# A change to a kernel

A Trainium2 kernel in raw Bass. Each change is traced through the code before it is run; then its result is given, and at the end why.

## The inputs

The reference program's inputs, by name, type and shape:

~~~text
x: float32 [8, 512, 256]
ctx_1024: float32 [8, 64, 256]
mask_BxSxS2_ff1: float32 [8, 512, 64]
L0_xattn_WQ: float32 [256, 256]
L0_xattn_bQ: float32 [256]
L0_xattn_WK: float32 [256, 256]
L0_xattn_bK: float32 [256]
L0_xattn_WV: float32 [256, 256]
L0_xattn_bV: float32 [256]
L0_xattn_Wp: float32 [256, 256]
L0_xattn_bp: float32 [256]
L0_ffn_W1: float32 [256, 1024]
L0_ffn_b1: float32 [1024]
L0_ffn_W2: float32 [1024, 256]
L0_ffn_b2: float32 [256]
L0_ffn_ln_gamma: float32 [256]
L0_ffn_ln_beta: float32 [256]
L0_ffn_Wr: float32 [256, 8]
L0_ffn_br: float32 [8]
~~~

## The kernel

This version passes the check below. Parts that the changes do not touch are left out, as marked.

~~~python
from contextlib import ExitStack
import concourse.bass as bass
from concourse import mybir
ALU = mybir.AluOpType
ACT = mybir.ActivationFunctionType
AX = mybir.AxisListType
F32 = mybir.dt.float32
F32R = mybir.dt.float32r
BF16 = mybir.dt.bfloat16
U16 = mybir.dt.uint16
U32 = mybir.dt.uint32
P = 128
# ... lines 13 to 15 left out
BITS = (15, 16)
# ... lines 17 to 19 left out
        self.handle, self.per = handle, per
    def at(self, batch, count=None):
        return (batch + 1) * self.per + (self.per if count is None else count)
def build_program(nc, x, ctx_in, mask, WQ, bQ, WK, bK, WV, bV, Wp, bp,
                  W1, b1, W2, b2, gamma, beta, Wr, br, out):
    B, S, D = x.shape
    CT = ctx_in.shape[1]
    F = W1.shape[1]
    E = Wr.shape[1]
    H = 16
    DK = D // H
    NT = S // P
    DC = D // P
    FC = F // P
    HH = H // 2
    R = S // H
    C = S // R
    CC = C // NT
# ... lines 38 to 43 stand in the diff
        return n - k + 1 if top else k
    SEARCH_N = [D * F, D * F, D * F, D * F, F, F, D, D]
    RANKS = [rank(n, s % 2 == 0) for s, n in enumerate(SEARCH_N)]
    NS = len(RANKS)
    WN = D * F // P
    ctx = ExitStack()
    def sb(name, shape, dt=F32):
        return ctx.enter_context(nc.sbuf_tensor(name, shape, dt))
    def sig(name, per=1):
        s = Signal(ctx.enter_context(nc.semaphore(name)), per)
        signals.append(s)
        return s
# ... lines 56 to 66 stand in the diff
        n = 1
        for d in shape:
# ... lines 69 to 74 left out
    region_a = sb("region_a", [P, 6 * H * CT])
    region_b = sb("region_b", [P, 2 * WN])
    region_c = [sb(f"region_c_{n}", [P, 4 * S], F32R) for n in ("hi", "lo")]
    region_d = [sb(f"region_d_{n}", [P, DC * S], F32R) for n in ("hi", "lo")]
# ... lines 79 to 91 left out
    kT = [view(r, DC * B * CT, DC, B * CT) for r in region_c]
# ... lines 93 to 100 left out
    wqp = [sb(f"wqp_{n}", [P, 2, DC, D], F32R) for n in ("hi", "lo")]
    bq = sb("bq", [P, DC])
    rows = sb("rows", [P, 3, D])
    bkb, bvb, bpb = (rows[:, n, :] for n in range(3))
    w1s = [sb(f"w1_{n}", [P, DC * F], F32R) for n in ("hi", "lo")]
    w2s = [sb(f"w2_{n}", [P, FC * D], F32R) for n in ("hi", "lo")]
    bias = sb("bias", [P, 2, FC + DC])
# ... lines 108 to 115 left out
    key = sb("key", [P, 4, WN], U16)
    skey = sb("skey", [P, 4, FC], U16)
    ind = [sb(f"ind{n}", [P, WN], BF16) for n in range(4)]
    sind = sb("sind", [P, 4, FC])
    sabs = sb("sabs", [P, FC + DC])
    ranks = sb("ranks", [P, NS])
    prefix = sb("prefix", [P, NS])
    cand = sb("cand", [P, NS])
    low = ps_m[:, 1, 2 * NS:3 * NS]
    lgr = ps_m[:, 0, 512 - NT * E:512].rearrange("p (t e) -> p t e", e=E)
# ... lines 126 to 131 stand in the diff
    thr = sb("thr", [P, NS, 2], U16)
    xa = sb("xa", [P, NT, D])
    x2 = sb("x2", [P, NT, D])
    mk = sb("mk", [P, NT, CT])
# ... lines 136 to 143 left out
    carry = sb("carry", [P, 1])
    tick = sb("tick", [P, 1])
# ... lines 146 to 153 stand in the diff
    on = sb("on", [P, NT, D])
    x2s = [sb(f"x2s_{n}", [P, DC, S], F32R) for n in ("hi", "lo")]
# ... lines 156 to 162 left out
    ld_w4 = [sem(f"ld_w{n}") for n in "qkvp"]
    ld_bq = sem("ld_bq")
    ld_route = sem("ld_route")
    ld_row = [sem(f"ld_row_{n}") for n in ("bk", "bv", "bp")]
    ld_ctx = sem("ld_ctx")
    ld_w = [sem(f"ld_w{n}") for n in "12"]
    ld_b = sem("ld_b12")
    ld_b2row = sem("ld_b2row")
    ld_again = [sem(f"ld_again_{n}") for n in range(2)]
    consts_ready = sem("consts_ready")
    eye_ready = sem("eye_ready")
    proj_hi = [sem(f"proj_hi_{n}") for n in "qkvp"]
    proj_lo = [sem(f"proj_lo_{n}") for n in "qkvp"]
    ctx_turned = sem("ctx_turned")
    ctx_hi = sem("ctx_hi")
    ctx_lo = sem("ctx_lo")
    kv_product = sem("kv_product")
# ... lines 180 to 186 stand in the diff
    kh_out = sem("kh_out")
    w_hi = sem("w_hi")
    w_lo = sem("w_lo")
    route_w = sem("route_w")
    route_sum = sem("route_sum")
    route_ready = sem("route_ready")
    key_ready = sem("key_ready")
    state_ready = sem("state_ready")
    key_mark = sem("key_mark")
    thr_ready = sem("thr_ready")
    tier_step = sem("tier_step")
    pw_ready = sem("pw_ready")
# ... lines 199 to 208 stand in the diff
    cand_step = sig("cand_step")
    low_step = sig("low_step")
    half_step = sig("half_step")
    x_in = sig("x_in", 16)
    xr_in = sig("xr_in", 16 * CC)
# ... lines 214 to 216 left out
    k_in = sig("k_in", 16 * HH)
    q_out = sig("q_out", 2 * 16 * DC)
    q_in = sig("q_in", 2 * 16)
    ln = [dict(stats=sig(f"ln{n}_stats", NT), mean=sig(f"ln{n}_mean", NT), var=sig(f"ln{n}_var", 2),
               rstd=sig(f"ln{n}_rstd"), shift=sig(f"ln{n}_shift"), xhat=sig(f"ln{n}_xhat", NT)) for n in range(2)]
# ... lines 222 to 227 left out
    s_product = sig("s_product", NT * DC)
    s_masked = sig("s_masked", NT * DC)
# ... lines 230 to 238 left out
    oT_hi = sig("oT_hi")
    oT_lo = sig("oT_lo")
    a_product = sig("a_product", 2)
    xr_biased = sig("xr_biased")
    x2_ready = sig("x2_ready", 2)
    x2_turned = sig("x2_turned")
    x2T_ready = sig("x2T_ready")
# ... lines 246 to 266 left out
    def three(eng, out_ap, a, b, first=True, last=True):
        eng.matmul(out_ap, a[0], b[0], start=first, stop=False)
        eng.matmul(out_ap, a[0], b[1], start=False, stop=False)
        return eng.matmul(out_ap, a[1], b[0], start=False, stop=last)
    def wait(eng, signal, batch, count=None):
        value = signal.at(batch, count)
        if not (isinstance(value, int) and value <= 0):
            eng.wait_ge(signal.handle, value)
# ... lines 275 to 281 left out
    def step_of(i, rnd):
        return AHEAD + 4 * i if rnd == 0 else BITS[0] - 1 + 4 * (i - TURN)
    def pipeline(eng, body, last_expert):
        body(0, 0, first=True)
        with eng.Fori(1, TURN) as i:
            body(i, 0)
        body(TURN, 1, turn=True)
# ... lines 289 to 295 left out
    def _(sp):
        def load_x(b):
            wait(sp, xT_turned, b - 1)
            sp.dma_start(xa[:], by_token(x[b])).then_inc(x_in.handle, 16)
        def load_residual(b):
            wait(sp, ln[1]["xhat"], b - 1)
            wait(sp, keep_in, b - 1)
            for cc in range(CC):
                sp.dma_start(x2[cc * R:(cc + 1) * R], by_query(x[b], cc)).then_inc(xr_in.handle, 16)
        def store_queries(b):
            for n, split in enumerate((q_hi, q_lo)):
                wait(sp, split, b)
                for m in range(DC):
                    sp.dma_start(q_scr[n, b].rearrange("h d c r -> (d c) h r")[m * P:(m + 1) * P],
                                 qn[n][:, m, :].rearrange("p (h r) -> p h r", r=R).bitcast(F32)).then_inc(q_out.handle, 16)
        def load_queries(b):
# ... lines 312 to 330 stand in the diff
            wait(sp, o_product, b - 1)
            for o in range(2):
                sp.dma_start(vbd[CT * o:CT * o + CT, :, DK * o:DK * o + DK],
                             v_scr[b].rearrange("t (c d) -> (t c) d", d=DK).rearrange("(g o k) d -> o k g d", k=CT, o=2)[o]).then_inc(v_in.handle, 16)
# ... lines 335 to 362 left out
        for b in range(B):
            sp.dma_start(kk[CT * (b % 2):CT * (b % 2) + CT, b // 2].rearrange("k (h d) -> k h d", d=DK),
                         k_scr[b].rearrange("t (c d) -> (t c) d", d=DK).rearrange("(h k) d -> k h d", k=CT)).then_inc(kk_in, 16)
        load_x(1)
        store_queries(0)
# ... lines 368 to 382 stand in the diff
        def body(i, rnd, first=False, last=False, turn=False):
            if not isinstance(i, int) or i + 2 < B:
                load_x(i + 2)
            load_residual(i)
# ... lines 387 to 394 stand in the diff
                sp.dma_start(wagain[:, 0].rearrange("p (c f) -> p c f", c=DC), W1.rearrange("(c p) f -> p c f", p=P)).then_inc(ld_again[0], 16)
                sp.dma_start(wagain[:, 1].rearrange("p (c d) -> p c d", c=FC), W2.rearrange("(c p) d -> p c d", p=P)).then_inc(ld_again[1], 16)
            wait(sp, x2T_ready, i)
# ... lines 398 to 400 left out
            if first:
                sp.wait_ge(w_lo, 2)
                sp.wait_ge(key_ready, 8)
            sp.dma_start(keep[:], x2[:]).then_inc(keep_in.handle, 16)
            if not first:
# ... lines 406 to 435 left out
    def _(pe):
        def w_of(n, c, cols):
            return [w[:, n, c, cols] for w in wqp]
        def turn_queries_input(b):
# ... lines 440 to 442 left out
            for c in range(DC):
                for t in range(NT):
                    mm = pe.transpose(ps_s[:, c, t * P:(t + 1) * P], xh[0][:, t, c * P:(c + 1) * P], ident[:])
            mm.then_inc(xT_turned.handle, 1)
        def queries(b):
            wait(pe, xT_hi, b)
            wait(pe, xT_lo, b)
            if not isinstance(b, int) or b > 0:
                wait(pe, pT_ready, b - 1, 2)
            for m in range(DC):
                for c in range(DC):
                    mm = three(pe, ps_s[:, m, :], w_of(0, c, slice(m * P, (m + 1) * P)),
                               [t[:, c, :] for t in xhT], c == 0, c == DC - 1)
                mm.then_inc(q_product.handle, 1)
        def scores(b, j, m):
            if j == 0:
# ... lines 459 to 471 stand in the diff
                wait(pe, s_masked, b)
            elif j == 1 and not last:
                wait(pe, xT_lo, b + 1)
            elif j == 2 and not last:
                wait(pe, q_lo, b + 1)
            else:
                wait(pe, pT_ready, b, j)
            for n in range(G):
                mm = pe.transpose(ps_s[:, n // 4, (n % 4) * P:(n % 4 + 1) * P], sc[:, j, n * P:(n + 1) * P], ident[:])
            mm.then_inc(p_turned.handle, 1)
        def values(b, j):
            wait(pe, pT_ready, b, j + 1)
            if j == 0:
                wait(pe, v_in, b)
                wait(pe, r_step, b - 1, 2)
            else:
                wait(pe, o_norm, b, j)
            for n in range(G):
                mm = pe.matmul(ps_m[:, 0, n * VW:(n + 1) * VW], pT[:, j % 2, n * P:(n + 1) * P], vbd[:, n, :],
                               start=True, stop=True)
            mm.then_inc(o_product.handle, 1)
        def turn_output(b):
            wait(pe, o_norm, b)
            wait(pe, pT_ready, b)
            for c in range(DC):
# ... lines 497 to 516 stand in the diff
            mm.then_inc(x2_turned.handle, 1)
        def router(b, t):
            if t == 0:
                wait(pe, x2T_ready, b)
            for c in range(DC):
                mm = pe.matmul(ps_m[:, 0, t * E:(t + 1) * E], x2T[:, c, t * P:(t + 1) * P], gw[:, c, :],
                               start=c == 0, stop=c == DC - 1)
            if t == NT - 1:
                mm.then_inc(r_product.handle, 1)
        def hidden(e, b, f):
# ... lines 527 to 534 left out
            for c in range(DC):
                mm = three(pe, ps_l[:, f % 2, :], [w[:, c * F + f * P:c * F + (f + 1) * P] for w in w1s],
                           [t[:, c, :] for t in x2s], c == 0, c == DC - 1)
            mm.then_inc(s["h_product"].handle, 1)
        def output(e, b, f):
# ... lines 540 to 545 left out
            for t in range(NT):
                mm = three(pe, ps_y[:, t // 2, (t % 2) * D:(t % 2) * D + D], [a[:, f % 4, t * P:(t + 1) * P] for a in gs],
                           [w[:, f * D:(f + 1) * D] for w in w2s], f == 0 and t % 2 == 0, f == FC - 1 and t % 2 == 1)
            mm.then_inc(s["y_step"].handle, 1)
        def count(k, s):
            wait(pe, below_step, k - 1)
            wait(pe, ind_ready, k, s + 1)
            for c in range(WN // P):
                mm = pe.matmul(ps_m[:, 1, s:s + 1], ind[s][:, c * P:(c + 1) * P], ones_bf[:, 0:1],
                               start=c == 0, stop=c == WN // P - 1)
            mm.then_inc(ind_counted.handle, 1)
        def total(k):
            wait(pe, cnt_ready, k)
            pe.matmul(ps_m[:, 1, NS:2 * NS], ones[:], cnt[:], start=True, stop=True).then_inc(total_ready.handle, 1)
        def keys_values(n, dst):
            pe.wait_ge(proj_lo[n + 1], 1)
            for k in range(KC):
                for c in range(DC):
                    mm = three(pe, dst[:, k // 2, (k % 2) * D:(k % 2) * D + D],
# ... lines 565 to 569 left out
        for c in range(DC):
            for k in range(KC):
                mm = pe.transpose(ps_m[:, c, k * P:(k + 1) * P], ctxt[:, k, c * P:(c + 1) * P], ident[:])
        mm.then_inc(ctx_turned, 1)
# ... lines 574 to 581 left out
        for c in range(DC):
            for k in range(KC):
# ... lines 584 to 600 stand in the diff
        total(1)
        scores(0, 3, 0)
        scores(0, 3, 1)
        pe.wait_ge(route_w, 2 * DC)
# ... lines 605 to 612 stand in the diff
            def h(f):
                if not first:
                    if f == 0:
                        pe.wait_ge(w_lo, 2)
                    hidden(0, i - 1, f)
            def o(f):
                if not first:
                    output(0, i - 1, f)
            def c(n, *which):
                if (n or not turn) and not (n and last):
                    for s in which:
                        count(k + n, s)
            def t(n):
                if (n or not turn) and not (n and last):
                    total(k + n)
            def r(*which):
                for n in which:
                    router(i, n)
# ... lines 631 to 691 stand in the diff
        def expert_alone(e, b):
            for f in range(FC):
                hidden(e, b, f)
                if f == 3 and e == 1 and isinstance(b, int):
# ... lines 696 to 709 left out
    def _(act):
        def high_queries_input(b):
            wait(act, xT_turned, b)
            wait(act, q_product, b - 1)
            act.activation(xhT[0][:], ps_s[:], ACT.Copy).then_inc(xT_hi.handle, 1)
        def high_queries(b):
            wait(act, q_out, b - 1)
            for m in range(DC):
                wait(act, q_product, b, m + 1)
                act.activation(qn[0][:, m, :], ps_s[:, m, :], ACT.Identity, bias=bq[:, m:m + 1]).then_inc(q_hi.handle, 1)
# ... lines 720 to 725 stand in the diff
            act.activation(pT[:, j % 2, :], ps_s[:].rearrange("p a b -> p (a b)"), ACT.Copy).then_inc(pT_ready.handle, 1)
        def high_output(b):
            wait(act, o_turned, b)
            wait(act, a_product, b - 1)
            act.activation(oT[0], ps_s[:], ACT.Copy).then_inc(oT_hi.handle, 1)
        def copy_x2(b):
# ... lines 732 to 735 left out
            act.activation(x2T, ps_s[:], ACT.Copy).then_inc(x2T_ready.handle, 1)
# ... lines 737 to 739 left out
        def gelu(e, b, f):
# ... lines 741 to 743 left out
            act.activation(g[:, f % 4, :], ps_l[:, f % 2, :], ACT.Gelu_apprx_tanh,
                           bias=bias[:, e, f:f + 1]).then_inc(s["gelu"].handle, 1)
            wait(act, s["y_step"], b if f >= 4 else b - 1, f - 3 if f >= 4 else f + 5)
            act.activation(gs[0][:, f % 4, :], ps_l[:, f % 2, :], ACT.Gelu_apprx_tanh,
                           bias=bias[:, e, f:f + 1]).then_inc(s["g_hi"].handle, 1)
        def high_x2(b):
            wait(act, x2T_ready, b)
# ... lines 751 to 753 left out
        act.activation(cT[0], ps_m[:], ACT.Copy).then_inc(ctx_hi, 1)
        high_queries_input(0)
# ... lines 756 to 759 left out
        act.wait_ge(ld_w[1], 16)
# ... lines 761 to 801 stand in the diff
                gelu(0, B - 1, f)
# ... lines 803 to 810 left out
    def _(pool):
        pool.memset(ident[:], 0.0).then_inc(consts_ready, 1)
        pool.wait_ge(consts_ready, 1)
        pool.affine_select(out=ident[:], in_=ident[:], compare_op=ALU.not_equal, fill=1.0, base=0,
                           pattern=[[-1, P]], channel_multiplier=1).then_inc(eye_ready, 1)
# ... lines 816 to 819 left out
        pool.memset(vbd[:], 0.0).then_inc(eye_ready, 1)
        pool.wait_ge(eye_ready, 2)
        root = float(DK) ** 0.5
        pool.memset(vbd[0:CT, :, 2 * DK:2 * DK + 1], root).then_inc(eye_ready, 1)
# ... lines 824 to 830 stand in the diff
            pool.tensor_tensor(rstd[n][:], var[n][:], mhalf[:], ALU.pow).then_inc(s["rstd"].handle, 1)
            wait(pool, s["rstd"], b)
            pool.tensor_tensor(shiftby[n][:], nmean[n][:], rstd[n][:], ALU.mult).then_inc(s["shift"].handle, 1)
        def normalise(n, b, src, *tiles):
            s = ln[n]
            if 0 in tiles:
                wait(pool, s["shift"], b)
                wait(pool, xT_turned if n == 0 else x2_turned, b - 1)
                pool.tensor_tensor(tick[:], mhalf[:, 0:1], mhalf[:, 0:1], ALU.add)
            for t in tiles:
                pool.tensor_scalar(xh[n][:, t, :], src[:, t, :], rstd[n][:, t:t + 1], shiftby[n][:, t:t + 1],
                                   ALU.mult, ALU.add).then_inc(s["xhat"].handle, 1)
        def shift(b, j):
            wait(pool, s_max, b, j + 1)
            m = sc[:, j, :].rearrange("p (h k) -> p h k", k=CT)
            pool.tensor_tensor(m, m, mx[:, j, :].unsqueeze(2).to_broadcast([P, H, CT]), ALU.subtract).then_inc(s_shifted.handle, 1)
        def router_rsqrt(b):
            wait(pool, r_step, b - 1, 1)
            pool.tensor_tensor(rvar[:], rstd[1][:], rstd[1][:], ALU.mult).then_inc(r_var.handle, 1)
            wait(pool, r_var, b, 1)
            pool.tensor_tensor(rvar[:], rvar[:], mv[1][:, :, 1], ALU.mult).then_inc(r_var.handle, 1)
            wait(pool, r_var, b, 2)
# ... lines 853 to 863 stand in the diff
            wait(pool, s["y_step"], b if f >= 4 else b - 1, f - 3 if f >= 4 else f + 5)
            pool.tensor_tensor(gs[1][:, f % 4, :], g[:, f % 4, :], gs[0][:, f % 4, :].bitcast(F32), ALU.subtract).then_inc(s["g_lo"].handle, 1)
        rsqrt(0, 0)
        normalise(0, 0, xa, 0, 1, 2, 3)
# ... lines 868 to 870 left out
        shift(0, 0)
        shift(0, 1)
        rsqrt(0, 1)
        normalise(0, 1, xa, 0, 1, 2, 3)
        pool.wait_ge(ld_row[2], 16)
        def body(i, rnd, first=False, last=False, turn=False):
            more = not isinstance(i, int) or i + 2 < B
            def low(f):
                if not first:
# ... lines 880 to 911 stand in the diff
        pipeline(pool, body, last_expert)
    @block.vector
    def _(dve):
# ... lines 915 to 918 left out
        def stats(n, b, src):
            s = ln[n]
            for t in range(NT):
                dve.bn_stats(stat[:, t, :], src[:, t, :]).then_inc(s["stats"].handle, 1)
            wait(dve, s["stats"], b)
            dve.memset(carry[:], 0.0)
            for t in range(NT):
                dve.bn_aggr(mv[n][:, t, :], stat[:, t, :]).then_inc(s["mean"].handle, 1)
            wait(dve, s["mean"], b)
            dve.tensor_scalar(var[n][:], mv[n][:, :, 1], EPS, None, ALU.add).then_inc(s["var"].handle, 1)
            dve.tensor_scalar(nmean[n][:], mv[n][:, :, 0], -1.0, None, ALU.mult).then_inc(s["var"].handle, 1)
# ... lines 930 to 937 left out
        def low_x2(b):
            wait(dve, ex[0]["x2_hi"], b)
            dve.tensor_tensor(x2s[1][:], x2T, x2s[0][:].bitcast(F32), ALU.subtract).then_inc(ex[0]["x2_lo"].handle, 1)
# ... lines 941 to 948 left out
        def top_scores(b, j):
            wait(dve, s_masked, b, DC * (j + 1))
            dve.tensor_reduce(mx[:, j, :], sc[:, j, :].rearrange("p (h k) -> p h k", k=CT), AX.X, ALU.max).then_inc(s_max.handle, 1)
        def normalise_output(b, j):
            o = ps_m[:, 0, 0:G * VW].rearrange("p (g v) -> p g v", v=VW)
            wait(dve, o_product, b, j + 1)
            dve.reciprocal(rs[:, j % 2, :].rearrange("p (g o) -> p g o", o=2), o[:, :, 2 * DK:VW]).then_inc(o_recip.handle, 1)
            wait(dve, o_recip, b, j + 1)
            if j == 0:
                wait(dve, o_turned, b - 1)
            for a in range(2):
                i = dve.tensor_tensor(
                    on[:, j, :].rearrange("p (g v) -> p g v", v=2 * DK)[:, :, a * DK:(a + 1) * DK],
                    o[:, :, a * DK:(a + 1) * DK],
                    rs[:, j % 2, :].rearrange("p (g o) -> p g o", o=2)[:, :, a:a + 1].to_broadcast([P, G, DK]), ALU.mult)
            i.then_inc(o_norm.handle, 1)
# ... lines 965 to 983 left out
        def logits(b):
            wait(dve, r_product, b)
            wait(dve, r_rstd, b)
            dve.tensor_tensor(lgr, ps_m[:, 0, 0:NT * E].rearrange("p (t e) -> p t e", e=E), over(rrstd[:]), ALU.mult).then_inc(r_step.handle, 1)
            wait(dve, r_step, b, 1)
            dve.tensor_tensor(lg[:], lgr, rc[:].unsqueeze(1).to_broadcast([P, NT, E]), ALU.add).then_inc(r_step.handle, 1)
            wait(dve, r_step, b, 2)
            dve.tensor_reduce(lmx[:], lg[:], AX.X, ALU.max).then_inc(r_step.handle, 1)
            wait(dve, r_step, b, 3)
            dve.tensor_tensor(lg[:], lg[:], over(lmx[:]), ALU.subtract).then_inc(r_step.handle, 1)
# ... lines 994 to 1003 left out
        def base(e, b):
# ... lines 1005 to 1010 left out
            for t in range(NT):
                weight = p0[:, t:t + 1] if e == 0 else acc[:, t, D:D + 1]
                onto = keep[:, t, :] if e == 0 else acc[:, t, 0:D]
                dve.scalar_tensor_tensor(onto, b2row[:, e, :], weight, onto, ALU.mult, ALU.add).then_inc(s["based"].handle, 1)
        def mix(e, b):
# ... lines 1016 to 1018 left out
            for t in range(NT):
                weight = p0[:, t:t + 1] if e == 0 else acc[:, t, D:D + 1]
                onto = keep[:, t, :] if e == 0 else acc[:, t, 0:D]
                dve.scalar_tensor_tensor(acc[:, t, 0:D], ps_y[:, t // 2, (t % 2) * D:(t % 2) * D + D], weight, onto,
                                         ALU.mult, ALU.add).then_inc(s["mixed"].handle, 1)
        def halfword(ap, upper):
# ... lines 1025 to 1031 stand in the diff
            dve.tensor_scalar(ind[s][:], key[:, key_of[rnd][s], :], cand[:, s:s + 1], None, ALU.is_le).then_inc(ind_ready.handle, 1)
# ... lines 1033 to 1039 stand in the diff
            wait(dve, total_ready, k - 1)
# ... lines 1041 to 1047 stand in the diff
            dve.tensor_tensor(fail[:], totals, ranks[:], ALU.is_lt).then_inc(failed.handle, 1)
            wait(dve, failed, k)
            wait(dve, low_step, k - 1)
            wait(dve, half_step, k - 1)
            dve.scalar_tensor_tensor(cand[:], fail[:], half[:, 0:1], low, ALU.mult, ALU.add).then_inc(cand_step.handle, 1)
            dve.tensor_tensor(fcnt[:], totals, fail[:], ALU.mult).then_inc(below_step.handle, 1)
            wait(dve, cand_step, k)
            dve.tensor_scalar(low, cand[:], half[:, 1:2], None, ALU.subtract).then_inc(low_step.handle, 1)
            wait(dve, below_step, k)
            dve.tensor_tensor(below[:], below[:], fcnt[:], ALU.max)
            wait(dve, low_step, k)
# ... lines 1059 to 1074 stand in the diff
            for n in range(2):
                dve.wait_ge(key_ready, 8 + 2 * n)
                for s in range(2):
                    dve.tensor_scalar(ind[s][:].bitcast(U16), key[:, n, :], prefix[:, 2 * n + s:2 * n + s + 1], 65535.0,
                                      ALU.not_equal, ALU.mult).then_inc(key_mark, 1)
                marks += 2
                dve.wait_ge(key_mark, marks)
                dve.tensor_tensor(key[:, n, :], ind[0][:].bitcast(U16), key[:, 2 + n, :], ALU.max).then_inc(key_ready, 1)
                dve.tensor_tensor(key[:, 2 + n, :], ind[1][:].bitcast(U16), key[:, 2 + n, :], ALU.max).then_inc(key_ready, 1)
            for s, (sk, v) in enumerate(small):
                mark = smark[:, s, sk]
                dve.tensor_scalar(mark, skey[:, s, sk], prefix[:, 4 + s:5 + s], 65535.0, ALU.not_equal, ALU.mult).then_inc(key_mark, 1)
# ... lines 1087 to 1150 left out
        top_scores(0, 0)
        decide(0)
# ... lines 1153 to 1155 left out
        top_scores(0, 1)
        counts(1)
        mask_scores(0, 2, 0)
        mask_scores(0, 2, 1)
        top_scores(0, 2)
        decide(1)
# ... lines 1162 to 1171 stand in the diff
            k = step_of(i, rnd)
            def cmp(n, *which):
# ... lines 1174 to 1180 stand in the diff
                    counts(k + n)
            def dec(n):
                if (n or not turn) and not (n and last):
                    decide(k + n)
            def mask_one(j, n, top=True):
                if not last:
                    mask_scores(i + 1, j, n)
                    if n == 1 and top:
                        top_scores(i + 1, j)
            def mask_top(j):
                if not last:
                    top_scores(i + 1, j)
            def masks(j):
                mask_one(j, 0)
                mask_one(j, 1)
# ... lines 1196 to 1252 stand in the diff
            def done_then(ins):
                steps[0] += 1
# ... lines 1255 to 1257 left out
            done_then(dve.tensor_scalar(tr, mag, limit[:, s:s + 1], -2.0, ALU.is_ge, ALU.mult))
            done_then(dve.scalar_tensor_tensor(tr, mag, limit[:, s + 1:s + 2], tr, ALU.is_le, ALU.add))
            done_then(dve.tensor_scalar(tr, tr, -1.0, SCALE, ALU.max, ALU.mult))
            dve.scalar_tensor_tensor(dst, tr, 1.0, w, ALU.add, ALU.mult).then_inc(done, 1)
        def last_expert():
            wait(dve, cand_step, sum(BITS) - 1)
            take_prefix()
            dve.wait_ge(state_ready, NS + 13)
# ... lines 1266 to 1288 left out
        def perturbed_expert(b, first=False):
# ... lines 1290 to 1298 left out
        perturbed_expert(0, first=True)
# ... lines 1300 to 1319 left out
~~~

## The check

Each version is built for the chip and then run in the instruction-level simulator with its race detector on. The run must end, and the outputs must be finite and agree with the reference within bounds. A version can fail by a data race, a semaphore race, a deadlock, NaN or inf, wrong values, a read of memory that it has not written, or a refusal by the build. The simulator fills memory that was never written with NaN and refuses most reads of bytes that still belong to an earlier tile.

## Change 1, to the kernel above

~~~diff
--- before.py
+++ after.py
@@ -38,6 +38,8 @@
     G = H // 2
     VW = 2 * DK + 2
     KC = B * CT // P
+    QG = 4
+    HP = P // 2
     assert (P, DC, R * C, HH * DK, 2 * CT, HH * CT) == (128, 2, S, P, P, 512)
     def rank(n, top):
         k = max(1, int(n * SPARSITY / 2))
@@ -56,11 +58,12 @@
     def sem(name):
         return ctx.enter_context(nc.semaphore(name))
     signals = []
+    key_of = [[0, 0, 1, 1], [0, 2, 1, 3]]
     ps_s, ps_l, ps_y, ps_m = (ctx.enter_context(nc.psum_tensor(f"ps_{n}", [P, 2, 512], F32)) for n in "slym")
     q_scr = nc.dram_tensor("q_scr", [2, B, H, DK, C, R], F32, kind="Internal").ap()
     v_scr = nc.dram_tensor("v_scr", [B, CT, D], F32, kind="Internal").ap()
     k_scr = nc.dram_tensor("k_scr", [B, CT, D], F32, kind="Internal").ap()
-    kh_scr = nc.dram_tensor("kh_scr", [B, P, 2 * DC * CT], F32, kind="Internal").ap()
+    kh_scr = nc.dram_tensor("kh_scr", [B, HP, 2 * QG * CT], F32, kind="Internal").ap()
     xt_scr = nc.dram_tensor("xt_scr", [B, P, DC * S], F32, kind="Internal").ap()
     acc_scr = nc.dram_tensor("acc_scr", [B, P, NT * (D + 1)], F32, kind="Internal").ap()
     def view(region, start, *shape):
@@ -126,6 +129,7 @@
     half = sb("half", [P, 2])
     below = sb("below", [P, NS])
     cnt = sb("cnt", [P, NS])
+    signs = sb("signs", [P, 1])
     fail = sb("fail", [P, NS])
     fcnt = sb("fcnt", [P, NS])
     smark = sb("smark", [P, 4, FC], U16)
@@ -146,8 +150,8 @@
     xh = [xa, sb("xh1", [P, NT, D])]
     xhT = [sb(f"xhT_{n}", [P, DC, S], F32R) for n in ("hi", "lo")]
     qn = [sb(f"qn_{n}", [P, DC, S], F32R) for n in ("hi", "lo")]
-    qs = [sb(f"qs_{n}", [P, DC, S], F32R) for n in ("hi", "lo")]
-    kbd = sb("kbd", [P, 2, DC, HH, CT], F32R)
+    qs = sb("qs", [P, QG, S], F32R)
+    kbd = sb("kbd", [P, 2, QG, H // QG, CT], F32R)
     vbd = sb("vbd", [P, G, VW])
     mx = sb("mx", [P, NT, H])
     rs = sb("rs", [P, 2, H])
@@ -180,7 +184,6 @@
     kv_biased = sem("kv_biased")
     kv_out = sem("kv_out")
     kk_in = sem("kk_in")
-    k0_lo_in = sem("k0_lo_in")
     k_turned = sem("k_turned")
     k_hi = sem("k_hi")
     k_lo = sem("k_lo")
@@ -199,10 +202,11 @@
     pw_hi = sem("pw_hi")
     pw_lo = sem("pw_lo")
     pb_ready = sem("pb_ready")
-    ind_ready = sig("ind_ready", 4)
-    ind_counted = sig("ind_counted", 4)
+    ind_ready = sig("ind_ready", 3)
+    ind_counted = sig("ind_counted", 3)
+    signs_summed = sig("signs_summed")
     sind_ready = sig("sind_ready")
-    cnt_ready = sig("cnt_ready", 2)
+    cnt_ready = sig("cnt_ready", 3)
     total_ready = sig("total_ready")
     failed = sig("failed")
     below_step = sig("below_step")
@@ -312,19 +316,15 @@
             wait(sp, q_out, b)
             wait(sp, s_product, b - 1)
             for n in range(2):
-                sp.dma_start(qs[n][:].bitcast(F32),
-                             q_scr[n, b].rearrange("h d c r -> (h d) (c r)").rearrange("(m p) s -> p m s", p=P)).then_inc(q_in.handle, 16)
-        def load_first_keys():
-            for h in range(HH):
-                rows_h = slice(DK * h, DK * h + DK)
-                sp.dma_start(kbd[rows_h, 0, :, h, :].bitcast(F32), kT[0][rows_h, :, 0:CT].bitcast(F32)).then_inc(k_in.handle, 16)
-                sp.dma_start(kbd[rows_h, 1, :, h, :].bitcast(F32), kT[1][rows_h, :, 0:CT].bitcast(F32)).then_inc(k0_lo_in, 16)
-        def load_context(b, first=False):
+                sp.dma_start(qs[n * HP:(n + 1) * HP].bitcast(F32),
+                             q_scr[n, b].rearrange("h d c r -> (h d) (c r)").rearrange("(m p) s -> p m s", p=HP)).then_inc(q_in.handle, 16)
+        def load_context(b):
             wait(sp, s_product, b - 1)
-            for h in range(0 if first else HH):
-                rows_h = slice(DK * h, DK * h + DK)
-                sp.dma_start(kbd[rows_h, :, :, h, :].rearrange("p n c k -> p (n c) k").bitcast(F32),
-                             kh_scr[b, rows_h].rearrange("p (n k) -> p n k", k=CT)).then_inc(k_in.handle, 16)
+            for n in range(2):
+                for h in range(H // QG):
+                    to = n * HP + DK * h
+                    sp.dma_start(kbd[to:to + DK, :, :, h, :].rearrange("p n m k -> p (n m) k").bitcast(F32),
+                                 kh_scr[b, DK * h:DK * h + DK].rearrange("p (n k) -> p n k", k=CT)).then_inc(k_in.handle, 16)
             wait(sp, s_masked, b - 1)
             for cc in range(CC):
                 sp.dma_start(mk[cc * R:(cc + 1) * R], by_query(mask[b], cc)).then_inc(mask_in.handle, 16)
@@ -368,15 +368,16 @@
         load_queries(0)
         sp.wait_ge(k_lo, 1)
         sp.wait_ge(eye_ready, 5)
-        load_first_keys()
         for n in range(2):
-            for c in range(DC):
-                sp.dma_start(kh_scr.rearrange("b p (n c k) -> n c p b k", n=2, c=DC)[n, c],
-                             kT[n][:, c].rearrange("p (b k) -> p b k", k=CT).bitcast(F32)).then_inc(kh_out, 16)
+            for m in range(QG):
+                half_rows = slice(HP * (m % 2), HP * (m % 2) + HP)
+                sp.dma_start(kh_scr.rearrange("b p (n m k) -> n m p b k", n=2, m=QG)[n, m],
+                             kT[n][half_rows, m // 2].rearrange("p (b k) -> p b k", k=CT).bitcast(F32)).then_inc(kh_out, 16)
         sp.wait_ge(kv_biased, 2 * KC)
         sp.dma_start(v_scr.rearrange("b t d -> (b t) d").rearrange("(k p) d -> p k d", p=P), kv[:, 1]).then_inc(kv_out, 16)
         sp.wait_ge(kv_out, 32)
-        load_context(0, first=True)
+        sp.wait_ge(kh_out, 16 * 2 * QG)
+        load_context(0)
         def put_expert(b):
             wait(sp, ex[0]["mixed"], b)
             sp.dma_start(acc_scr[b], acc[:].rearrange("p t d -> p (t d)")).then_inc(ex[0]["acc_io"].handle, 16)
@@ -387,8 +388,6 @@
             if not last:
                 store_queries(i + 1)
                 load_queries(i + 1)
-                if first:
-                    sp.wait_ge(kh_out, 16 * 2 * DC)
                 load_context(i + 1)
             else:
                 wait(sp, o_product, i)
@@ -459,13 +458,15 @@
                 wait(pe, q_in, b)
                 wait(pe, k_in, b)
                 wait(pe, x2_ready, b - 1, m + 1)
-            elif (j, m) in ((1, 1), (2, 0)):
+            elif j == 2:
                 wait(pe, x2T_ready, b - 1)
-                wait(pe, s_masked, b, DC * (j - 1) + m + 1)
             else:
                 wait(pe, s_masked, b, DC * (j - 1) + m + 1)
-            three(pe, ps_s[:, m, :], [t[:, m, j * P:(j + 1) * P] for t in qs],
-                  [kbd[:, n, m].rearrange("p h k -> p (h k)") for n in range(2)]).then_inc(s_product.handle, 1)
+            for g in (2 * m, 2 * m + 1):
+                for n in range(2):
+                    mm = pe.matmul(ps_s[:, m, (g % 2) * D:(g % 2) * D + D], qs[:, g, j * P:(j + 1) * P],
+                                   kbd[:, n, g].rearrange("p h k -> p (h k)"), start=n == 0, stop=n == 1)
+            mm.then_inc(s_product.handle, 1)
         def turn_probs(b, j, last=False):
             wait(pe, p_exp, b, j + 1)
             if j == 0:
@@ -497,20 +498,20 @@
                 for t in range(NT):
                     mm = pe.transpose(ps_s[:, c, t * P:(t + 1) * P], on[:, t, c * P:(c + 1) * P], ident[:])
             mm.then_inc(o_turned.handle, 1)
-        def project(b):
-            wait(pe, oT_hi, b)
-            wait(pe, oT_lo, b)
-            for t in range(NT):
+        def project(b, n):
+            if n == 0:
+                wait(pe, oT_hi, b)
+                wait(pe, oT_lo, b)
+            for t in (2 * n, 2 * n + 1):
                 for c in range(DC):
                     mm = three(pe, ps_s[:, t // 2, (t % 2) * D:(t % 2) * D + D],
                                [o[:, c, t * P:(t + 1) * P] for o in oT], w_of(1, c, slice(0, D)), c == 0, c == DC - 1)
-                if t % 2:
-                    mm.then_inc(a_product.handle, 1)
+            mm.then_inc(a_product.handle, 1)
         def turn_x2(b):
             wait(pe, ln[1]["xhat"], b)
             wait(pe, x2_ready, b)
             if not isinstance(b, int) or b + 1 < B:
-                wait(pe, s_masked, b + 1, 3)
+                wait(pe, s_masked, b + 1, 4)
             for c in range(DC):
                 for t in range(NT):
                     mm = pe.transpose(ps_s[:, c, t * P:(t + 1) * P], xh[1][:, t, c * P:(c + 1) * P], ident[:])
@@ -584,17 +585,16 @@
                 mm = pe.transpose(ps_l[:, c, k * P:(k + 1) * P], kk[:, k, c * P:(c + 1) * P], ident[:])
         mm.then_inc(k_turned, 1)
         pe.wait_ge(consts_ready, 5)
-        for s in range(4):
+        for s in range(3):
             count(0, s)
         pe.wait_ge(proj_lo[3], 1)
-        pe.wait_ge(k0_lo_in, 16 * HH)
         wait(pe, q_lo, 0)
         scores(0, 0, 0)
         scores(0, 0, 1)
         total(0)
         scores(0, 1, 0)
         scores(0, 1, 1)
-        for s in range(4):
+        for s in range(3):
             count(1, s)
         scores(0, 2, 0)
         scores(0, 2, 1)
@@ -605,8 +605,6 @@
         for c in range(DC):
             mm = pe.matmul(ps_m[:, 0, 0:E], ones[:], bw[:, c, :], start=c == 0, stop=c == DC - 1)
         mm.then_inc(route_sum, 1)
-        for s in range(4):
-            count(2, s)
         pe.wait_ge(route_ready, 1)
         def body(i, rnd, first=False, last=False, turn=False):
             k = step_of(i, rnd)
@@ -631,61 +629,64 @@
             def s(j, m):
                 if not last:
                     scores(i + 1, j, m)
-            if not turn:
-                total(k - 1)
-            else:
-                total(k)
+            p = k if turn else k - 1
             turn_probs(i, 0, last)
             h(0)
             if not last:
                 turn_queries_input(i + 1)
+            count(p, 0)
+            count(p, 1)
             h(1)
+            count(p, 2)
+            turn_probs(i, 1, last)
             values(i, 0)
-            c(0, 0, 1, 2, 3)
-            turn_probs(i, 1, last)
-            h(2)
-            t(0)
+            total(p)
             if not last:
                 queries(i + 1)
+            c(0, 0)
             values(i, 1)
             turn_probs(i, 2, last)
-            c(1, 0, 1, 2, 3)
+            c(0, 1)
+            h(2)
+            c(0, 2)
             turn_probs(i, 3, last)
             values(i, 2)
-            t(1)
             h(3)
+            t(0)
+            values(i, 3)
+            h(4)
+            turn_output(i)
             o(0)
-            values(i, 3)
             o(1)
-            turn_output(i)
-            h(4)
+            project(i, 0)
+            project(i, 1)
+            c(1, 0)
             h(5)
-            c(2, 0)
-            project(i)
-            c(2, 1)
-            o(2)
             s(0, 0)
-            c(2, 2)
+            c(1, 1)
             s(0, 1)
             h(6)
             s(1, 0)
-            c(2, 3)
+            c(1, 2)
+            s(1, 1)
             h(7)
-            t(2)
+            t(1)
+            o(2)
             turn_x2(i)
             o(3)
-            s(1, 1)
-            r(0, 1)
-            c(3, 0)
             s(2, 0)
-            c(3, 1)
+            c(2, 0)
+            r(0)
+            c(2, 1)
+            r(1)
+            c(2, 2)
+            s(2, 1)
+            r(2)
+            s(3, 0)
             o(4)
+            r(3)
             o(5)
-            c(3, 2)
-            s(2, 1)
-            c(3, 3)
-            s(3, 0)
-            r(2, 3)
+            t(2)
             s(3, 1)
             o(6)
             o(7)
@@ -720,6 +721,10 @@
         def probs(b, j):
             wait(act, s_shifted, b, j + 1)
             act.activation(sc[:, j, :], sc[:, j, :], ACT.Exp).then_inc(p_exp.handle, 1)
+        def sum_signs(k, rnd):
+            wait(act, cand_step, k - 1)
+            act.activation(ind[3][:], key[:, key_of[rnd][3], :], ACT.Sign, bias=cand[:, 3:4], scale=-1.0,
+                           accum_out=signs[:]).then_inc(signs_summed.handle, 1)
         def turned(b, j):
             wait(act, p_turned, b, j + 1)
             wait(act, o_product, b if j >= 2 else b - 1, j - 1 if j >= 2 else j + 3)
@@ -761,41 +766,57 @@
         act.activation(w2s[0][:], wraw[:, 1, :], ACT.Copy).then_inc(w_hi, 1)
         act.wait_ge(k_turned, 1)
         act.activation(kT[0], ps_l[:], ACT.Copy).then_inc(k_hi, 1)
+        act.wait_ge(state_ready, NS + 5)
+        act.wait_ge(key_ready, 6)
+        sum_signs(0, 0)
         probs(0, 0)
+        sum_signs(1, 0)
         probs(0, 1)
+        sum_signs(2, 0)
         def body(i, rnd, first=False, last=False, turn=False):
             def more_gelu(f):
                 if not first:
                     gelu(0, i - 1, f)
+            k = step_of(i, rnd)
+            def cmp(n):
+                if (n or not turn) and not (n and last):
+                    sum_signs(k + n, rnd)
             turned(i, 0)
             probs(i, 2)
-            probs(i, 3)
+            if not last:
+                high_queries_input(i + 1)
             if not first:
                 router_exp(i - 1)
-            if not last:
-                high_queries_input(i + 1)
             more_gelu(0)
             turned(i, 1)
+            more_gelu(1)
             if not last:
                 high_queries(i + 1)
+            probs(i, 3)
             turned(i, 2)
-            more_gelu(1)
+            cmp(0)
             turned(i, 3)
             more_gelu(2)
             more_gelu(3)
             high_output(i)
             more_gelu(4)
+            if turn:
+                act.wait_ge(key_ready, 16)
+                act.wait_ge(state_ready, NS + 12)
+            cmp(1)
             more_gelu(5)
             more_gelu(6)
             if first:
                 act.wait_ge(w_lo, 2)
                 act.wait_ge(key_ready, 8)
             copy_x2(i)
+            cmp(2)
+            more_gelu(7)
             high_x2(i)
-            more_gelu(7)
             if not last:
                 probs(i + 1, 0)
                 probs(i + 1, 1)
+            cmp(3)
         def last_expert():
             router_exp(B - 1)
             for f in range(FC):
@@ -824,7 +845,7 @@
         pool.wait_ge(eye_ready, 3)
         pool.memset(vbd[CT:P, :, 2 * DK + 1:2 * DK + 2], root).then_inc(eye_ready, 1)
         pool.wait_ge(eye_ready, 4)
-        pool.memset(kbd[:].rearrange("p n c h k -> p (n c h k)").bitcast(F32), 0.0).then_inc(eye_ready, 1)
+        pool.memset(kbd[:].rearrange("p n m h k -> p (n m h k)").bitcast(F32), 0.0).then_inc(eye_ready, 1)
         def rsqrt(n, b):
             s = ln[n]
             wait(pool, s["var"], b)
@@ -853,11 +874,12 @@
             pool.tensor_tensor(rvar[:], rvar[:], epsb[:], ALU.add).then_inc(r_var.handle, 1)
             wait(pool, r_var, b)
             pool.tensor_tensor(rrstd[:], rvar[:], mhalf[:], ALU.pow).then_inc(r_rstd.handle, 1)
-        def bias_residual(b):
-            wait(pool, xr_in, b)
-            for t in range(NT):
-                i = pool.tensor_tensor(x2[:, t, :], x2[:, t, :], bpb, ALU.add)
-            i.then_inc(xr_biased.handle, 1)
+        def bias_residual(b, t):
+            if t == 0:
+                wait(pool, xr_in, b)
+            i = pool.tensor_tensor(x2[:, t, :], x2[:, t, :], bpb, ALU.add)
+            if t == NT - 1:
+                i.then_inc(xr_biased.handle, 1)
         def low_part(e, b, f):
             s = ex[e]
             wait(pool, s["g_hi"], b, f + 1)
@@ -880,32 +902,33 @@
                     low_part(0, i - 1, f)
             shift(i, 2)
             shift(i, 3)
-            bias_residual(i)
+            bias_residual(i, 0)
             low(0)
+            bias_residual(i, 1)
+            low(1)
+            low(2)
             if more:
                 rsqrt(0, i + 2)
-            low(1)
+            low(3)
+            bias_residual(i, 2)
+            bias_residual(i, 3)
             if more:
                 normalise(0, i + 2, xa, 0)
-            low(2)
-            low(3)
             low(4)
-            low(5)
             if more:
-                normalise(0, i + 2, xa, 1)
+                normalise(0, i + 2, xa, 1, 2)
             rsqrt(1, i)
             normalise(1, i, x2, 0, 1, 2, 3)
+            low(5)
+            router_rsqrt(i)
             if not last:
                 shift(i + 1, 0)
-            router_rsqrt(i)
-            if more:
-                normalise(0, i + 2, xa, 2)
             low(6)
             low(7)
+            if not last:
+                shift(i + 1, 1)
             if more:
                 normalise(0, i + 2, xa, 3)
-            if not last:
-                shift(i + 1, 1)
         def last_expert():
             for f in range(FC):
                 low_part(0, B - 1, f)
@@ -1025,7 +1048,6 @@
             return ap.bitcast(U16).rearrange("p (n two) -> p n two", two=2)[:, :, upper]
         small = [(slice(0, FC), slice(0, FC)), (slice(0, FC), slice(0, FC)),
                  (slice(0, DC), slice(FC, FC + DC)), (slice(0, DC), slice(FC, FC + DC))]
-        key_of = [[0, 0, 1, 1], [0, 2, 1, 3]]
         def compare(k, rnd, s):
             wait(dve, cand_step, k - 1)
             wait(dve, ind_counted, k - 1, s + 1)
@@ -1033,7 +1055,7 @@
         def compare_small(k):
             dve.tensor_tensor(sind[:], skey[:], cand[:, 4:NS].unsqueeze(2).to_broadcast([P, 4, FC]), ALU.is_le).then_inc(sind_ready.handle, 1)
         def compares(k, rnd):
-            for s in range(4):
+            for s in range(3):
                 compare(k, rnd, s)
             compare_small(k)
         def counts(k):
@@ -1041,7 +1063,9 @@
             wait(dve, sind_ready, k)
             dve.tensor_reduce(cnt[:, 4:NS], sind[:], AX.X, ALU.add).then_inc(cnt_ready.handle, 1)
             wait(dve, ind_counted, k)
-            dve.tensor_copy(cnt[:, 0:4], ps_m[:, 1, 0:4]).then_inc(cnt_ready.handle, 1)
+            dve.tensor_copy(cnt[:, 0:3], ps_m[:, 1, 0:3]).then_inc(cnt_ready.handle, 1)
+            wait(dve, signs_summed, k)
+            dve.tensor_scalar(cnt[:, 3:4], signs[:], 0.5, float(WN // 2), ALU.mult, ALU.add).then_inc(cnt_ready.handle, 1)
         def decide(k):
             wait(dve, total_ready, k)
             totals = ps_m[:, 1, NS:2 * NS]
@@ -1059,16 +1083,17 @@
             dve.tensor_scalar(half[:], half[:], 0.5, None, ALU.mult).then_inc(half_step.handle, 1)
         def start_round(bits):
             dve.memset(below[:], 0.0).then_inc(state_ready, 1)
-            dve.memset(cand[:], float(2 ** (bits - 1) - 1)).then_inc(state_ready, 1)
-            dve.memset(low, float(2 ** (bits - 2) - 1)).then_inc(state_ready, 1)
+            dve.memset(cand[:], float(2 ** (bits - 1)) - 0.5).then_inc(state_ready, 1)
+            dve.memset(low, float(2 ** (bits - 2)) - 0.5).then_inc(state_ready, 1)
             dve.memset(half[:, 0:1], float(2 ** (bits - 1))).then_inc(state_ready, 1)
             dve.memset(half[:, 1:2], float(2 ** (bits - 3))).then_inc(state_ready, 1)
         def take_prefix():
-            dve.tensor_scalar(prefix[:], cand[:], 0.5, None, ALU.add).then_inc(state_ready, 1)
+            dve.tensor_copy(prefix[:], cand[:]).then_inc(state_ready, 1)
         def second_round():
             wait(dve, cand_step, BITS[0] - 1)
             wait(dve, half_step, BITS[0] - 1)
             wait(dve, ind_counted, BITS[0] - 1)
+            wait(dve, signs_summed, BITS[0] - 1)
             take_prefix()
             dve.wait_ge(state_ready, NS + 6)
             marks = 1
@@ -1162,10 +1187,8 @@
         compares(2, 0)
         mask_scores(0, 3, 0)
         mask_scores(0, 3, 1)
-        top_scores(0, 3)
         dve.wait_ge(route_sum, 1)
         dve.tensor_tensor(rc[:], ps_m[:, 0, 0:E], brb[:], ALU.add).then_inc(route_ready, 1)
-        counts(2)
         wait(dve, x_in, 1)
         stats(0, 1, xa)
         def body(i, rnd, first=False, last=False, turn=False):
@@ -1174,7 +1197,7 @@
                 if (n or not turn) and not (n and last):
                     for s in which:
                         compare(k + n, rnd, s)
-                        if s == 3:
+                        if s == 2:
                             compare_small(k + n)
             def cnts(n):
                 if (n or not turn) and not (n and last):
@@ -1196,57 +1219,54 @@
             def second_keys():
                 for n in range(2):
                     dve.tensor_copy(key[:, 2 + n, :], halfword(wraw[:, n, :], 0)).then_inc(key_ready, 1)
-            if turn:
-                decide(k)
-                second_round()
-            else:
-                decide(k - 1)
-            cmp(0, 0, 1, 2, 3)
+            p = k if turn else k - 1
             if not last:
                 low_queries_input(i + 1)
+            top_scores(i, 3)
+            counts(p)
+            decide(p)
+            if turn:
+                second_round()
+            cmp(0, 0)
             normalise_output(i, 0)
-            cnts(0)
-            if not isinstance(i, int) or i + 2 < B:
-                wait(dve, x_in, i + 2)
-                stats(0, i + 2, xa)
-            dec(0)
-            cmp(1, 0, 1)
             if not last:
                 low_queries(i + 1)
-            cmp(1, 2, 3)
+            cmp(0, 1)
             normalise_output(i, 1)
-            cnts(1)
-            normalise_output(i, 2)
-            dec(1)
+            cmp(0, 2)
             if first:
                 second_keys()
             else:
                 probabilities(i - 1)
+            if not isinstance(i, int) or i + 2 < B:
+                wait(dve, x_in, i + 2)
+                stats(0, i + 2, xa)
+            cnts(0)
+            normalise_output(i, 2)
             normalise_output(i, 3)
-            cmp(2, 0)
             if not first:
                 base(0, i - 1)
+            dec(0)
             low_output(i)
-            cmp(2, 1, 2)
+            cmp(1, 0, 1, 2)
             add_residual(i)
             stats(1, i, x2)
-            cmp(2, 3)
             masks(0)
+            cnts(1)
+            masks(1)
+            dec(1)
+            cmp(2, 0, 1, 2)
+            masks(2)
             cnts(2)
-            mask_one(1, 0)
-            dec(2)
-            cmp(3, 0, 1)
-            mask_one(1, 1)
-            cmp(3, 2, 3)
-            low_x2(i)
-            masks(2)
+            logits(i)
             mask_one(3, 0)
             mask_one(3, 1, False)
-            cnts(3)
-            mask_top(3)
-            logits(i)
+            dec(2)
+            low_x2(i)
+            cmp(3, 0, 1)
             if not first:
                 mix(0, i - 1)
+            cmp(3, 2)
         steps = [0]
         def perturb(dst, w, mag, tr, s, done):
             limit = thr[:].rearrange("p s two -> p (s two)").bitcast(F32)
~~~

### Trace

1. The hunks, in order.
 - QG = 4 and HP = 64 are added. `key_of` moves up. kh_scr becomes [B, 64, 2*4*CT].
 - `signs` [P,1] is new. qs becomes one [P,4,S] tile, and kbd becomes [P,2,4,4,CT].
 - k0_lo_in goes. ind_ready and ind_counted have per 3, cnt_ready has per 3, and signs_summed is new.
 - SP: new query, kh_scr and kbd loads. The kh_out wait moves before load_context(0).
 - PE: `scores` has new waits and matmuls on ps_s. `project` is split, turn_x2 waits for s_masked 4, and three counts replace four. The prologue and body are reordered.
 - ACT: sum_signs and a reordered body.
 - Pool: bias_residual per t, and a reorder.
 - DVE: three compares, the sign count, half-integer candidates, a copied prefix, and a reorder.

2. Do the new query and key layouts agree? The assert gives DC = 2, CT = 64 and HH = 8, so DK = 16, D = 256 and H = 16. `qs[n*HP:(n+1)*HP]` takes rows m*64+p of q, high parts on partitions 0-63 and low parts on 64-127. kh_scr slot m takes `kT[n][half_rows, m // 2]`: m = 0 is chunk 0 rows 0-63, m = 1 is chunk 0 rows 64-127, and m = 3 is chunk 1 rows 64-127. That is feature m*64+p again. For n = 1, h = 3, `to` = 112, and rows 112-127 take kh_scr rows 48-63. Both halves hold the same keys, and the remaining blocks stay zero from the memset behind `sp.wait_ge(eye_ready, 5)`. The (n m) merge has steps 1024 and 256 with four m, so it is regular.

3. Is the product right? `kbd[:, 0, g]` gives (qhi+qlo)*khi and `kbd[:, 1, g]` adds klo. For m = 1, g = 2 fills columns 0-255 and g = 3 fills columns 256-511 of bank 1. The second `start` clears the bank's bits only after the first group has finished, and the PSUM page says data stays. Head order 4g+h matches the old order 8m+h.

4. DMA counts: load_context issues 2*4 = 8 loads, matching `16 * HH` for k_in. kh_scr stores give 16*8 = 128, matching `16 * 2 * QG`. Queries give 32. All agree.

5. Do half-integer candidates end on the right integer? With 15 bits, cand = 16383.5, low = 8191.5, half = 16384 and 4096. A failure gives 24575.5, a success 8191.5. Moves halve down to 0.5 at update 14, so the final value is an integer: cand+0.5 on failure, cand-0.5 otherwise. `tensor_copy(prefix, cand)` is therefore the answer itself. Round two starts at 32767.5, which is exact in fp32.

6. Sign sum: sign(cand-key) is never zero, so the sum is 2*cnt-WN, and 0.5*sum+WN/2 is cnt. cnt_ready gets three increments: the reduce, the copy and the tensor_scalar. `signs` is rewritten at k only after `cand_step, k - 1`, which follows counts(k-1) through total. DVE changes cand at k only after total_ready(k), hence after signs_summed(k). second_round waits for signs_summed before altering the keys. On the turn ACT waits for key_ready 16 and state_ready NS+12. The latter fits last_expert's NS+13 after one take_prefix.

7. Search steps: the prologue covers comparisons 0, 1 and 2, and counting of 2 moves to body(0) as p. In the turn body k = 14 and n = 0 is skipped, so p = 14, compared by the previous body's n = 3. In the last body only n = 0 runs. No step is lost.

8. Is there a cycle in the body? PE count(p) needs comparisons from the previous body. total(p) needs counts(p), which need top_scores(i,3) and the sign sum from before. ACT cmp(0) follows turned(i,2), which needs o_product 1, already issued. values(i,3) needs normalise_output(i,2), behind cnts(0), whose three counts come earlier on PE. ACT gelu(6) needs y_step 3, from o(2), which precedes turn_x2. gelu(7) needs o(3), right after turn_x2. turn_x2 needs s_masked 4, met by masks(1), before DVE cnts(2). DVE logits need r(3), behind s(3,0) and o(4), and mask(2,0) precedes. low_x2 needs high_x2, which needs only gelu(7). No cycle appears.

9. `scores` for j = 2 now has only `wait(pe, x2T_ready, b - 1)`. In the steady state (b = i+1) turn_x2(i) waits for `s_masked, b + 1, 4`, so all four masks of j = 0 and 1 are done, and x2T_ready(i) frees both banks. That is closed for b >= 1.

10. Is it closed for b = 0? The prologue issues scores(0,1,0), scores(0,1,1), count(1,0..2), scores(0,2,0), scores(0,2,1). No turn_x2 precedes. `at(-1)` is 0*1+1 = 1, the initial credit (x_in at batch 0 asks for 32 after one DMA of 16, so credits exist). The wait for x2T_ready is met at once. The removed line `wait(pe, s_masked, b, DC * (j - 1) + m + 1)` asked for mask (1,0) or (1,1) before the overwrite.

11. Does anything else order it? Between them PE waits only on `below_step, 0` and `ind_ready, 1, s + 1`. below_step(0) comes in decide(0). ind_ready(1) comes from compares(1,0), in DVE lines 1153-1155, left out, which sit between decide(0) and top_scores(0,1). The printed next trip is decide(1), `compares(2, 0)`, `mask_scores(0, 3, 0)`, `mask_scores(0, 3, 1)`. With the same shape, compares(1,0) precedes mask_scores(0,1,*), so ind_ready(1,3) says nothing about those masks. PE may then write ps_s bank 0 while DVE still has mask_scores(0,1,0) to read there: a write after read with no edge and the same bank on two engines, which the PSUM page calls a collision. If the hidden lines put the masks first, DVE's in-order queue would close it.

12. Remaining: bias_residual increments at t = 3 only, behind four in-order adds. project(b,n) increments twice, matching per 2. `count` drops s = 3 everywhere printed, and ind[3] is then written by ACT alone during the search.

13. Weighing: layout, counts, search arithmetic and cycle checks close. The open place is scores(0,2,m) in the prologue, which lost its s_masked wait and leans on a credit. The forecast is a data race on ps_s between PE's scores(0,2,0) and DVE's mask_scores(0,1,0), with the hidden DVE order as the only doubt.

Verdict before the run: it fails with a data race (chance of passing: 27 in 100).

### Result

The version failed with a data race.

~~~text
PsumBankConflict: PSUM bank conflict (core 0): PE WRITE(ps_s) and the earlier DVE READ(ps_s) both use PSUM bank 0, partitions 0-31, and nothing orders them: the earlier instruction is DVE instruction #85 and engine PE is only synchronized with DVE instructions through #83.
Prior Instruction I-6546 : DVE TensorTensor wait:S[s_product]>=11 out=[dt.float32@region_a_set+1024:[[6144, 128], [1, 512]]] in=[dt.float32@ps_s_set:[[1024, 128], [1, 512]], dt.float32@mk_set+64:[[256, 128], [0, 8], [1, 64]]] op=AluOpType.mult  update:S[s_masked]++1
Current Instruction I-992 :  PE Matmult wait:S[x2T_ready]>=1 out=[dt.float32@ps_s_set:[[1024, 128], [1, 256]]] in=[dt.float32r@kbd_set:[[2048, 128], [1, 256]], dt.float32r@qs_set+256:[[2048, 128], [1, 128]]] start_tensor_calc=True stop_tensor_calc=False tile_size=(128, 128) tile_position=(0, 0) 
~~~

## Trying a fix

Steps 10 and 11 found this fault. PE I-992, with `S[x2T_ready]>=1` and `qs_set+256`, is `scores(0, 2, 0)` passing on the credit; DVE I-6546, with `S[s_product]>=11` and `mk_set+64`, is `mask_scores(0, 1, 0)`, instruction #85, while PE is synchronized through #83.

~~~diff
--- before.py
+++ after.py
@@ -461,4 +461,5 @@
             elif j == 2:
                 wait(pe, x2T_ready, b - 1)
+                wait(pe, s_masked, b, DC * (j - 1) + m + 1)
             else:
                 wait(pe, s_masked, b, DC * (j - 1) + m + 1)
~~~

`scores(0, 2, m)` now waits for `s_masked` 11 and 12, which the two masks of j = 1 supply, so each bank is read before PE overwrites it. In the body `turn_x2` already asks for count 4, so the wait adds no new edge there. In the prologue those masks need only `scores(0, 1, m)`, issued earlier, plus likely `compares(1, 0)`. The main risk is a second fault in the wide reordering that this race hid. Chance of passing: 77 in 100.

The patched version passed the check.

The run confirms that the `s_masked` wait closes the race and that no second fault shows in the simulator; the patched version was not run on a chip. The patch cures the fault. It gives up only PE's early start on `scores(0, 2, m)`. One reading is too narrow: "those masks need only `scores(0, 1, m)`"; the message shows the mask also reads `mk_set`, which SP loads. "plus likely `compares(1, 0)`" guesses at left-out DVE lines.

## Why change 1 failed

A starting credit orders nothing at batch 0. The kernel before the change asked for `s_masked` beside the x2T wait at (2, 0), and through its `else` at (2, 1), so these lines were protected there.

By the PSUM page, two engines in one bank and quadrant at once raise PSUM_COLLISION, and colliding reads mostly get wrong data. On a chip the result could be wrong when timing lets them meet (not run).

The trace in hindsight. The forecast was right. Step 10 decided it, by evaluating the wait at b = 0, and step 11 followed the pair to the write after read. Its doubt rested on left-out DVE lines 1153-1155, and the message settles it.

Step 8 is false in "high_x2, which needs only gelu(7)": the code also prints `wait(act, x2T_ready, b)`, and lines 751 to 753 are left out. Step 10 credits the removed line with mask (1, 1) too; that one was asked for by the `else`, which `scores(0, 2, 1)` took before the change. Neither touches the verdict. The run of the patched version ended and its outputs agreed with the reference, so no cycle and no wrong search result showed, in the simulator only.

To carry over. When a wait is dropped because another signal implies it in the steady state, evaluate that signal for the first batch, where the starting credit may meet it at once and order nothing.
